# Software-pipelined expert loop: reordered TensorE stages across blocks, with matching changes to the ScalarE, VectorE and load-queue handshakes

A Trainium2 kernel in raw Bass, reviewed for correctness before it was run.

## The reference

~~~python
import numpy as np
import jax
import jax.numpy as jnp
def _softmax(x, axis=-1):
    return jax.nn.softmax(x, axis=axis)
def _gelu(x):
    return jax.nn.gelu(x, approximate=True)
def _silu(x):
    return jax.nn.silu(x)
def _sigmoid(x):
    return jax.nn.sigmoid(x)
def _layernorm(x, axis=-1, eps=1e-05):
    m = jnp.mean(x, axis=axis, keepdims=True)
    v = jnp.var(x, axis=axis, keepdims=True)
    return (x - m) / jnp.sqrt(v + eps)
def _scatter_add(tgt, idx, src, axis=0):
    return tgt.at[idx].add(src)
def _segment_sum(src, seg, n):
    return jax.ops.segment_sum(src, seg, n)
kernel_name = 'mk_gnn_ffn_d1_gnn_r32_6f23ae'
def setup_inputs(seed: int=0):
    np.random.seed(seed)
    _w = jnp.asarray
    def _rec_inputs():
        import jax
        import jax.numpy as jnp
        _gk = jax.random.key(seed)
        x = -0.0002117 + 1 * jax.random.normal(jax.random.fold_in(_gk, 1), (3125, 256), jnp.float32)
        src = jax.random.randint(jax.random.fold_in(_gk, 2), (50000,), 0, 3125, jnp.int32)
        dst = jax.random.randint(jax.random.fold_in(_gk, 3), (50000,), 0, 3125, jnp.int32)
        _o = jnp.argsort(dst, stable=True)
        src = src[_o]
        dst = dst[_o]
        edge_weight = 0.000714719 + 1.00021 * jax.random.normal(jax.random.fold_in(_gk, 12), (50000,), jnp.float32)
        return (x, src, dst, edge_weight)
    x, src, dst, edge_weight = _rec_inputs()
    def _L0_gnn_setup():
        import jax, jax.numpy as jnp
        import numpy as np
        N = 3125
        E = 100000
        D = 256
        LN_EPS = 1e-05
        def _safe(x):
            return jnp.nan_to_num(x, nan=0.0, posinf=0.0, neginf=0.0)
        def _layernorm(h, g, b):
            mu = jnp.mean(h, axis=-1, keepdims=True)
            var = jnp.mean(jnp.square(h - mu), axis=-1, keepdims=True)
            return (h - mu) * jax.lax.rsqrt(var + LN_EPS) * g + b
        def _gcn_conv(h, row, col, ew, dis, W, b):
            xw = h @ W
            norm = dis[row] * ew * dis[col]
            msg = norm[:, None] * xw[row]
            agg = jax.ops.segment_sum(msg, col, num_segments=N)
            agg = agg + (dis * dis)[:, None] * xw
            return agg + b
        key = jax.random.key(seed)
        ks = jax.random.split(key, 8)
        x = jax.random.normal(ks[0], (N, D), dtype=jnp.float32)
        edge_index = jax.random.randint(ks[1], (2, E), 0, N, dtype=jnp.int64)
        edge_weight = jax.random.normal(ks[2], (E,), dtype=jnp.float32)
        s = 1.0 / np.sqrt(D)
        W1 = jax.random.uniform(ks[3], (D, D), jnp.float32, -s, s)
        W2 = jax.random.uniform(ks[4], (D, D), jnp.float32, -s, s)
        b1 = jax.random.uniform(ks[5], (D,), jnp.float32, -s, s)
        b2 = jax.random.uniform(ks[6], (D,), jnp.float32, -s, s)
        ln_g1 = jnp.ones((D,), jnp.float32)
        ln_b1 = jnp.zeros((D,), jnp.float32)
        ln_g2 = jnp.ones((D,), jnp.float32)
        ln_b2 = jnp.zeros((D,), jnp.float32)
        return dict(x=x, edge_index=edge_index, edge_weight=edge_weight, W1=W1, b1=b1, ln_g1=ln_g1, ln_b1=ln_b1, W2=W2, b2=b2, ln_g2=ln_g2, ln_b2=ln_b2)
    _L0_gnn_all = _L0_gnn_setup()
    _L0_gnn_in = {k: v for k, v in _L0_gnn_all.items() if k in ('W1', 'b1', 'ln_g1', 'ln_b1', 'W2', 'b2', 'ln_g2', 'ln_b2')}
    del _L0_gnn_all
    def _L0_ffn_setup():
        import jax, jax.numpy as jnp
        import numpy as np
        B, S, H, F, E, K = (8, 128, 256, 512, 16, 2)
        EPS = 1e-05
        key = jax.random.key(seed)
        ks = jax.random.split(key, 9)
        sc = 0.02
        return {'x': jax.random.normal(ks[0], (B, S, H), dtype=jnp.float32), 'gate_w': jax.random.normal(ks[1], (H, E), dtype=jnp.float32) * sc, 'gate_b': jnp.zeros((E,), dtype=jnp.float32), 'w1': jax.random.normal(ks[2], (E, H, F), dtype=jnp.float32) * sc, 'b1': jnp.zeros((E, F), dtype=jnp.float32), 'w2': jax.random.normal(ks[3], (E, F, H), dtype=jnp.float32) * sc, 'b2': jnp.zeros((E, H), dtype=jnp.float32), 'gamma': jnp.ones((H,), dtype=jnp.float32), 'beta': jnp.zeros((H,), dtype=jnp.float32)}
    _L0_ffn_all = _L0_ffn_setup()
    _L0_ffn_in = {k: v for k, v in _L0_ffn_all.items() if k in ('gate_w', 'gate_b', 'w1', 'b1', 'w2', 'b2', 'gamma', 'beta')}
    del _L0_ffn_all
    return {'x': x, 'src': src, 'dst': dst, 'edge_weight': edge_weight, 'L0_gnn_W1': _L0_gnn_in['W1'], 'L0_gnn_b1': _L0_gnn_in['b1'], 'L0_gnn_ln_g1': _L0_gnn_in['ln_g1'], 'L0_gnn_ln_b1': _L0_gnn_in['ln_b1'], 'L0_gnn_W2': _L0_gnn_in['W2'], 'L0_gnn_b2': _L0_gnn_in['b2'], 'L0_gnn_ln_g2': _L0_gnn_in['ln_g2'], 'L0_gnn_ln_b2': _L0_gnn_in['ln_b2'], 'L0_ffn_gate_w': _L0_ffn_in['gate_w'], 'L0_ffn_gate_b': _L0_ffn_in['gate_b'], 'L0_ffn_w1': _L0_ffn_in['w1'], 'L0_ffn_b1': _L0_ffn_in['b1'], 'L0_ffn_w2': _L0_ffn_in['w2'], 'L0_ffn_b2': _L0_ffn_in['b2'], 'L0_ffn_gamma': _L0_ffn_in['gamma'], 'L0_ffn_beta': _L0_ffn_in['beta']}
def reference(x, src, dst, edge_weight, L0_gnn_W1, L0_gnn_b1, L0_gnn_ln_g1, L0_gnn_ln_b1, L0_gnn_W2, L0_gnn_b2, L0_gnn_ln_g2, L0_gnn_ln_b2, L0_ffn_gate_w, L0_ffn_gate_b, L0_ffn_w1, L0_ffn_b1, L0_ffn_w2, L0_ffn_b2, L0_ffn_gamma, L0_ffn_beta):
    import jax
    import jax.numpy as jnp
    def _L0_gnn_ref(x, edge_index, edge_weight, W1, b1, ln_g1, ln_b1, W2, b2, ln_g2, ln_b2):
        import jax, jax.numpy as jnp
        import numpy as np
        N = 3125
        E = 100000
        D = 256
        LN_EPS = 1e-05
        def _safe(x):
            return jnp.nan_to_num(x, nan=0.0, posinf=0.0, neginf=0.0)
        def _layernorm(h, g, b):
            mu = jnp.mean(h, axis=-1, keepdims=True)
            var = jnp.mean(jnp.square(h - mu), axis=-1, keepdims=True)
            return (h - mu) * jax.lax.rsqrt(var + LN_EPS) * g + b
        def _gcn_conv(h, row, col, ew, dis, W, b):
            xw = h @ W
            norm = dis[row] * ew * dis[col]
            msg = norm[:, None] * xw[row]
            agg = jax.ops.segment_sum(msg, col, num_segments=N)
            agg = agg + (dis * dis)[:, None] * xw
            return agg + b
        row, col = (edge_index[0], edge_index[1])
        h = _safe(x)
        ew = jnp.clip(jnp.abs(_safe(edge_weight.reshape(-1))), 1e-06, None)
        deg = jax.ops.segment_sum(ew, col, num_segments=N) + 1.0
        dis = jax.lax.rsqrt(deg)
        for W, b, g, be in ((W1, b1, ln_g1, ln_b1), (W2, b2, ln_g2, ln_b2)):
            h_res = h
            h = _gcn_conv(h, row, col, ew, dis, W, b)
            h = _safe(h)
            h = _safe(_layernorm(h, g, be))
            h = jax.nn.relu(h)
            h = _safe(h)
            h = _safe(h + h_res)
        return h
    def _L0_ffn_ref(x, gate_w, gate_b, w1, b1, w2, b2, gamma, beta):
        import jax, jax.numpy as jnp
        import numpy as np
        B, S, H, F, E, K = (8, 128, 256, 512, 16, 2)
        EPS = 1e-05
        gate_logits = x @ gate_w + gate_b
        topk_vals, topk_idx = jax.lax.top_k(gate_logits, K)
        topk_w = jax.nn.softmax(topk_vals, axis=-1)
        h = jax.nn.relu(jnp.einsum('bsh,ehf->bsef', x, w1) + b1)
        expert_out = jnp.einsum('bsef,efh->bseh', h, w2) + b2
        sel = jnp.take_along_axis(expert_out, topk_idx[:, :, :, None], axis=2)
        moe = jnp.sum(topk_w[..., None] * sel, axis=2)
        y = x + moe
        mu = jnp.mean(y, axis=-1, keepdims=True)
        var = jnp.var(y, axis=-1, keepdims=True)
        return (y - mu) / jnp.sqrt(var + EPS) * gamma + beta
    edge_index = jnp.stack([src, dst])
    x = x + _L0_gnn_ref(_layernorm(x, axis=-1), edge_index, edge_weight, L0_gnn_W1, L0_gnn_b1, L0_gnn_ln_g1, L0_gnn_ln_b1, L0_gnn_W2, L0_gnn_b2, L0_gnn_ln_g2, L0_gnn_ln_b2)
    x = x + _L0_ffn_ref(_layernorm(x, axis=-1)[None], L0_ffn_gate_w, L0_ffn_gate_b, L0_ffn_w1, L0_ffn_b1, L0_ffn_w2, L0_ffn_b2, L0_ffn_gamma, L0_ffn_beta)[0]
    return x
_drawn_inputs = setup_inputs
def setup_inputs(seed=0):
    import zlib
    import numpy as np
    out = dict(_drawn_inputs(seed))
    spreads = {'L0_gnn_ln_g1': (1.0, 0.2),
     'L0_gnn_ln_b1': (0.0, 0.1),
     'L0_gnn_ln_g2': (1.0, 0.2),
     'L0_gnn_ln_b2': (0.0, 0.1),
     'L0_ffn_gate_b': (0.0, 0.388),
     'L0_ffn_b1': (0.0, 0.8),
     'L0_ffn_b2': (0.0, 0.356),
     'L0_ffn_gamma': (1.0, 0.2),
     'L0_ffn_beta': (0.0, 0.1)}
    factors = {'L0_ffn_w1': 3.011}
    for name, (base, spread) in spreads.items():
        noise = np.random.default_rng([zlib.crc32(name.encode()), seed]).standard_normal(out[name].shape)
        drawn = base * np.exp(spread * noise) if base else spread * noise
        out[name] = jnp.asarray(drawn.astype(out[name].dtype))
    for name, factor in factors.items():
        out[name] = (out[name] * factor).astype(out[name].dtype)
    return out
~~~

## The kernel before

This version passed the check below.

Parts that the change does not touch are left out, as marked.

~~~python
from contextlib import ExitStack
import concourse.bass as bass
from concourse import mybir
F32 = mybir.dt.float32
BF16 = mybir.dt.bfloat16
I32 = mybir.dt.int32
U32 = mybir.dt.uint32
U16 = mybir.dt.uint16
ALU = mybir.AluOpType
ACT = mybir.ActivationFunctionType
AX_X = mybir.AxisListType.X
P = 128
N, D, E = 3125, 256, 50000
EXPERTS, F = 16, 512
EPS = 1e-5
KD, KF = D // P, F // P
NT = -(-N // P)
LAST = N - (NT - 1) * P
ET = -(-E // P)
EFULL = E // P
EREST = E - EFULL * P
EC = -(-ET // P)
GROUP = 8
RING = 2 * GROUP
STEPS = -(-(ET + NT - 1) // RING) * RING
BANKS, BANK = 8, 512
SLOTS, SLOT = BANKS, BANK
UN = 5
BLOCKS = (2 * N + EXPERTS * (P - 1)) // P
ROWS = BLOCKS * P
def program(nc, x, src, dst, edge_weight, gw1, gb1, gg1, gn1, gw2, gb2, gg2, gn2,
            gate_w, gate_b, ew1, eb1, ew2, eb2, gamma, beta, out):
    table = nc.dram_tensor("scaled_rows", (NT * P, D), F32, kind="Internal").ap()
    x1_dram = nc.dram_tensor("after_gnn", (NT * P, D), F32, kind="Internal").ap()
    rows_in = nc.dram_tensor("expert_rows_in", (ROWS, D), F32, kind="Internal").ap()
    rows_out = nc.dram_tensor("expert_rows_out", (ROWS, D), F32, kind="Internal").ap()
    with ExitStack() as outer:
        def sem(name):
            return outer.enter_context(nc.semaphore(name))
        def keep(name, shape, dt=F32):
            return outer.enter_context(nc.sbuf_tensor(name, shape, dt))
# ... lines 42 to 50 left out
        ps = outer.enter_context(nc.psum_tensor("ps", [P, BANKS * BANK], F32))
# ... lines 52 to 55 left out
        with ExitStack() as ctx:
            route(nc, sem, locals(), logits,
                  lambda name, shape, dt=F32: ctx.enter_context(nc.sbuf_tensor(name, shape, dt)))
        experts(nc, sem, locals())
def gnn(nc, sem, g):
# ... lines 61 to 65 left out
    with ExitStack() as ctx:
        def sb(name, shape, dt=F32):
            return ctx.enter_context(nc.sbuf_tensor(name, shape, dt))
# ... lines 69 to 121 left out
        with nc.Block() as block:
# ... lines 123 to 156 left out
            def _(pool):
# ... lines 158 to 160 left out
                pool.memset(xin[:, NT - 1, :], 0.0).then_inc(padded, 1)
                pool.memset(ident[:, :], 0.0).then_inc(consts, 1)
                pool.memset(ones[:, :], 1.0).then_inc(consts, 1)
                pool.memset(ones_f[:, :], 1.0).then_inc(consts, 1)
# ... lines 165 to 183 left out
            def _(dve):
                n = [0]
                def link(ins):
                    n[0] += 1
                    ins.then_inc(v, 1)
                    dve.wait_ge(v, n[0])
                dve.wait_ge(consts, 14)
                dve.wait_ge(edges_in, 16 * 9)
                link(dve.tensor_copy(e_f[:, 0:2, :, :], e_int[:, :, :, :]))
                for c in range(EC):
                    ins = dve.tensor_scalar(before[:, c, :], bounds[:, :], e_f[:, 0, c, P - 1:P], None, ALU.is_gt)
                ins.then_inc(tiles_cmp, 1)
                ew = e_f[:, 2, :, :]
                link(dve.tensor_scalar(bad_e[:, :, :], ew, 0.0, 0.0, ALU.mult, ALU.not_equal))
# ... lines 198 to 202 left out
                link(dve.tensor_scalar(first[0:NT, :], ps_b[0:NT, 0:1], part[0:NT, 0:1], None, ALU.add))
                dve.tensor_scalar(begun[0:NT, :], iota[0:NT, :], first[0:NT, 0:1], None, ALU.is_ge).then_inc(first_ready, 1)
                link(dve.memset(ends_f[:, NT - 1:NT], STEPS))
                link(dve.tensor_tensor(ends_f[:, 0:NT - 1], ps_a[:, 1:NT], iota[:, 1:NT], ALU.add))
# ... lines 207 to 211 left out
                for c in range(EC):
                    ins = dve.tensor_scalar(pick[:, c, :], edge_of[:, :], part[:, c:c + 1], None, ALU.is_equal)
                ins.then_inc(pick_ready, 1)
                link(dve.tensor_copy(node_i[:, :], node_of[:, :]))
                link(dve.tensor_scalar(slot_off[:, :], node_i[:, :], SLOTS - 1, 9, ALU.bitwise_and, ALU.logical_shift_left))
# ... lines 217 to 222 left out
                for t in range(NT):
                    link(dve.bn_stats(stats[:, :], xin[:, t, :]))
                    ins = dve.bn_aggr(mv[:, t, :], stats[:, :])
                    if t < NT - 1:
                        link(ins)
                ins.then_inc(var_ready, 1)
                dve.wait_ge(std_ready, 1)
                link(dve.reciprocal(rstd[:, :], rstd[:, :]))
# ... lines 231 to 243 left out
            def _(pe):
# ... lines 245 to 247 left out
                for c in range(EC):
                    mm = pe.matmul(ps_b[0:NT, 0:1], before[:, c, :], ones[:, 0:1], start=(c == 0), stop=(c == EC - 1))
                mm.then_inc(tiles_sum, 1)
                pe.wait_ge(first_ready, 1)
                pe.matmul(ps_c[:, 0:STEPS], ones[0:NT, :], begun[0:NT, :], start=True, stop=True).then_inc(node_ps, 1)
                pe.wait_ge(pick_ready, 1)
                for k, ps in ((0, ps_d), (1, ps_b), (2, ps_a)):
                    for c in range(EC):
                        mm = pe.matmul(ps[:, 0:STEPS], e_f[:, k, c, :], pick[:, c, :], start=(c == 0), stop=(c == EC - 1))
                mm.then_inc(step_ps, 1)
        ring_free = sem("ring_free")
        s_ready = sem("s_ready")
# ... lines 260 to 263 left out
        def edge_pass(q):
            base = STEPS * q
            width = D if q else 1
            with nc.Block() as block:
                @block.vector
                def _(dve):
                    if q == 0:
                        dve.memset(scratch[:, 0:1], 0.0).then_inc(ring_free, RING)
                    with dve.Fori(0, STEPS // RING) as i:
                        for k in range(RING):
                            if k % GROUP == 0:
                                dve.wait_ge(ring_free, i * RING + (base + k + GROUP))
                            dve.tensor_scalar(smat[:, k, :], iota[:, 0:P], rel[:, bass.ds(i * RING + k, 1)],
                                              wgt[:, bass.ds(i * RING + k, 1)], ALU.is_equal, ALU.mult).then_inc(s_ready, 1)
                if q:
                    @block.gpsimd
                    def _(pool):
                        with pool.Fori(0, STEPS // RING) as i:
                            for k in range(RING):
                                if k % GROUP == 0:
# ... lines 284 to 286 left out
                                    pool.tensor_copy(idx[:, k:k + GROUP],
                                                     src_i[:, bass.ds(i * RING + k, GROUP)]).then_inc(staged, 1)
                                    pool.wait_ge(staged, 2)
                                pool.indirect_dma_start(
# ... lines 291 to 294 left out
                def _(pe):
# ... lines 296 to 298 left out
                    if q == 0:
                        mm.then_inc(slot_free, SLOTS)
                    regs = [pe.alloc_register(f"slot{q}_{k}") for k in range(GROUP)]
                    last = pe.alloc_register(f"last{q}")
                    with pe.Fori(0, STEPS // RING) as i:
                        for k in range(RING):
                            if k % GROUP == 0:
                                pe.reg_load(regs, slot_off[0:1, bass.ds(i * RING + k, GROUP)])
                                pe.reg_load(last, node_next[0:1, bass.ds(i * RING + (k + GROUP - 1), 1)])
                                pe.wait_ge(slot_free, pe.snap(last, min_val=1, max_val=NT) + NT * q)
                            pe.wait_ge(s_ready, i * RING + (base + k + 1))
                            if q:
# ... lines 311 to 316 left out
                def _(act):
                    regs = [act.alloc_register(f"end{q}_{k}") for k in range(GROUP)]
                    for t in range(NT):
# ... lines 320 to 322 left out
                        s = (t % SLOTS) * SLOT
                        act.wait_ge(ring_free, act.snap(regs[t % GROUP], min_val=RING, max_val=RING + STEPS) + base)
                        target = sums[:, t, :] if q else deg[:, t:t + 1]
                        act.activation(target, ps_slot[:, s:s + width], ACT.Copy).then_inc(evac, 1)
                        act.wait_ge(evac, NT * q + t + 1)
                        act.activation(ps_slot[:, s:s + width], zeros[:, 0:width], ACT.Copy).then_inc(slot_free, 1)
        edge_pass(0)
        tv, table_out = sem("table_chain"), sem("table_out")
# ... lines 331 to 354 left out
        def post(q):
# ... lines 356 to 361 left out
            with nc.Block() as block:
                @block.gpsimd
                def _(pool):
                    if layer == 0:
                        pool.memset(scratch[:, 3:4], 0.0).then_inc(turned, 1)
                    with pool.Fori(0, NT // UN) as i:
                        for k in range(UN):
# ... lines 369 to 372 left out
                            pool.tensor_tensor(u[:, :], sums[:, bass.ds(i * UN + k, 1), :].rearrange("p a d -> p (a d)"),
                                               scaled[:, bass.ds(i * UN + k, 1), :].rearrange("p a d -> p (a d)"),
                                               ALU.add).then_inc(u_ready, 1)
                @block.tensor
                def _(pe):
                    with pe.Fori(0, NT // UN) as i:
                        for k in range(UN):
                            pe.wait_ge(u_ready, i * UN + (base + k + 1))
                            for c in range(KD):
                                mm = pe.transpose(ps_a[:, c * P:(c + 1) * P], u[:, c * P:(c + 1) * P], ident[:, :])
                            mm.then_inc(turned, 1)
                            pe.wait_ge(ut_ready, i * UN + (base + k + 1))
                            pe.wait_ge(y_taken, i * UN + (base + k + 1))
                            for c in range(KD):
                                mm = pe.matmul(ps_b[:, 0:D], ut[:, c, :], wmat[:, layer, c, :], start=(c == 0), stop=(c == KD - 1))
                            mm.then_inc(y_ps, 1)
                            if layer:
                                pe.wait_ge(x2_ready, i * UN + (k + 1))
                                for c in range(KD):
                                    mm = pe.transpose(ps_c[:, c * P:(c + 1) * P], x2s[:, c * P:(c + 1) * P], ident[:, :])
                                mm.then_inc(x2_turned, 1)
                                pe.wait_ge(x2t_ready, i * UN + (k + 1))
                                for c in range(KD):
                                    mm = pe.matmul(ps_d[:, 0:EXPERTS], x2t[:, c, :], gwt[:, c, :], start=(c == 0), stop=(c == KD - 1))
                                mm.then_inc(logit_ps, 1)
                @block.scalar
                def _(act):
                    with act.Fori(0, NT // UN) as i:
                        for k in range(UN):
                            act.wait_ge(turned, i * UN + (base + k + 2))
                            act.activation(ut[:, :, :].rearrange("p c q -> p (c q)"), ps_a[:, 0:D], ACT.Copy).then_inc(ut_ready, 1)
                            for j in range(norms):
                                act.wait_ge(var_ready, nstd(i, k, j) - 1)
                                act.activation(small[:, 2:3], small[:, 1:2], ACT.Sqrt, bias=eps[:, 0:1]).then_inc(std_ready, 1)
                            if layer:
                                act.wait_ge(x2_turned, i * UN + (k + 1))
                                act.activation(x2t[:, :, :].rearrange("p c q -> p (c q)"), ps_c[:, 0:D], ACT.Copy).then_inc(x2t_ready, 1)
                @block.vector
                def _(dve):
                    n = [0]
                    def link(ins):
                        n[0] += 1
                        ins.then_inc(v, 1)
                        dve.wait_ge(v, n[0])
                    def tile(a, t):
# ... lines 418 to 420 left out
                    with dve.Fori(0, NT // UN) as i:
                        dve.sem_clear(v)
                        n[0] = 0
                        for k in range(UN):
                            t = i * UN + k
                            dve.wait_ge(y_ps, i * UN + (base + k + 1))
                            ins = dve.scalar_tensor_tensor(y[:, :], ps_b[:, 0:D], dis[:, bass.ds(t, 1)], bias, ALU.mult, ALU.add)
                            ins.then_inc(y_taken, 1)
                            dve.wait_ge(y_taken, i * UN + (base + k + 2))
                            link(dve.tensor_scalar(bad[:, :], y[:, :], 0.0, 0.0, ALU.mult, ALU.not_equal))
# ... lines 431 to 439 left out
                            link(dve.copy_predicated(y[:, :], bad[:, :], zeros[:, 0:D]))
                            link(dve.scalar_tensor_tensor(z[:, :], y[:, :], 0.0, tile(h, t), ALU.max, ALU.add))
                            link(dve.tensor_scalar(bad[:, :], z[:, :], 0.0, 0.0, ALU.mult, ALU.not_equal))
                            link(dve.copy_predicated(z[:, :], bad[:, :], zeros[:, 0:D]))
                            if layer == 0:
                                dve.tensor_copy(tile(h, t), z[:, :])
                                dve.tensor_scalar(tile(scaled, t), z[:, :], dis[:, bass.ds(t, 1)], None,
                                                  ALU.mult).then_inc(tile_done, 1)
                            else:
                                link(dve.tensor_tensor(z[:, :], z[:, :], tile(xin, t), ALU.add))
                                dve.tensor_copy(tile(xin, t), z[:, :]).then_inc(tile_done, 1)
                                link(dve.bn_stats(stats[:, :], z[:, :]))
# ... lines 452 to 458 left out
                                dve.wait_ge(logit_ps, i * UN + (k + 1))
                                dve.tensor_tensor(tile(logits, t), ps_d[:, 0:EXPERTS], gbias[:, :], ALU.add)
                @block.sync
                def _(sp):
# ... lines 463 to 466 left out
                    sp.wait_ge(table_out, 16 * (NT // UN) * (q + 1))
        x2t = sb("x2t", [P, KD, P])
        edge_pass(1)
        post(1)
        edge_pass(2)
        post(2)
def route(nc, sem, g, logits, sb):
    ones, below = g["ones"], g["below"]
    slot_id, top_w, w_off, ps_a, ps_b = g["slot_id"], g["top_w"], g["w_off"], g["ps_a"], g["ps_b"]
    one = [sb(f"one{k}", [P, NT, EXPERTS]) for k in range(2)]
    cand = sb("cand", [P, NT, EXPERTS])
# ... lines 478 to 487 left out
    blk_start = sb("blk_start", [P, EXPERTS])
    bnum = sb("bnum", [P, BLOCKS])
    over = sb("over", [P, BLOCKS, EXPERTS])
    eid_b = sb("eid_b", [P, BLOCKS])
    slot_f = sb("slot_f", [P, 2, NT])
    gap = sb("gap", [P, NT])
# ... lines 494 to 499 left out
    def over_e(a):
        return a.rearrange("p (n e) -> p n e", e=1).to_broadcast(row)
    def over_n(a):
        return a.rearrange("p (n e) -> p n e", n=1).to_broadcast(row)
    with nc.Block() as block:
        @block.gpsimd
        def _(pool):
            pool.iota(eids[:, :], pattern=[[1, EXPERTS]], base=0, channel_multiplier=0,
                      allow_small_or_imprecise_dtypes=True).then_inc(rc, 1)
            pool.iota(bnum[:, :], pattern=[[1, BLOCKS]], base=0, channel_multiplier=0,
                      allow_small_or_imprecise_dtypes=True).then_inc(rc, 1)
            pool.memset(neg[:, :, :], -3.4e38).then_inc(rc, 1)
# ... lines 512 to 526 left out
        def _(dve):
            n = [0]
            def link(ins):
                n[0] += 1
                ins.then_inc(v, 1)
                dve.wait_ge(v, n[0])
            dve.wait_ge(rc, 5)
            for k in range(2):
                link(dve.tensor_reduce(best[:, k, :], logits[:, :, :], AX_X, ALU.max))
                link(dve.tensor_tensor(cand[:, :, :], logits[:, :, :], over_e(best[:, k, :]), ALU.is_equal))
                link(dve.tensor_scalar(cand[:, :, :], cand[:, :, :], -float(EXPERTS), float(EXPERTS), ALU.mult, ALU.add))
                link(dve.tensor_tensor(cand[:, :, :], cand[:, :, :], over_n(eids[:, :]), ALU.add))
                link(dve.tensor_reduce(which[:, k, :], cand[:, :, :], AX_X, ALU.min))
                link(dve.tensor_scalar(which[:, k, :], which[:, k, :], EXPERTS - 1.0, None, ALU.min))
# ... lines 541 to 544 left out
            dve.tensor_tensor(gap[:, :], best[:, 1, :], best[:, 0, :], ALU.subtract).then_inc(gapped, 1)
            link(dve.tensor_tensor(work[:, :, :], one[0][:, :, :], one[1][:, :, :], ALU.add))
            dve.tensor_tensor(both[:, :, :], work[:, :, :], over_e(live[:, :]), ALU.mult).then_inc(ready, 1)
            dve.wait_ge(ex, 1)
            link(dve.tensor_scalar(top_w[:, 0, :], eg[:, :], 1.0, None, ALU.add))
            link(dve.reciprocal(top_w[:, 0, :], top_w[:, 0, :]))
            link(dve.tensor_tensor(top_w[:, 1, :], top_w[:, 0, :], eg[:, :], ALU.mult))
            link(dve.memset(carry[:, 0, :], 0.0))
            dve.wait_ge(counted, 1)
            for t in range(NT):
                link(dve.tensor_tensor(carry[:, t + 1, :], carry[:, t, :], ps_b[:, t * EXPERTS:(t + 1) * EXPERTS], ALU.add))
            link(dve.tensor_scalar(nblk[:, 0, :], carry[:, NT, :], P - 1.0, None, ALU.add))
            link(dve.tensor_copy(count_i[:, :], nblk[:, 0, :]))
            link(dve.tensor_scalar(count_i[:, :], count_i[:, :], 7, None, ALU.logical_shift_right))
            link(dve.tensor_copy(nblk[:, 1, :], count_i[:, :]))
            link(dve.tensor_copy(blk_end[:, :], nblk[:, 1, :]))
            for e in range(1, EXPERTS):
                link(dve.tensor_tensor(blk_end[:, e:e + 1], blk_end[:, e:e + 1], blk_end[:, e - 1:e], ALU.add))
            link(dve.tensor_tensor(blk_start[:, :], blk_end[:, :], nblk[:, 1, :], ALU.subtract))
            link(dve.tensor_scalar(blk_start[:, :], blk_start[:, :], float(P), None, ALU.mult))
            link(dve.tensor_tensor(work[:, :, :], carry[:, 0:NT, :],
                                   ps_a[:, 0:NT * EXPERTS].rearrange("p (n e) -> p n e", e=EXPERTS), ALU.add))
            link(dve.tensor_tensor(work[:, :, :], work[:, :, :], over_n(blk_start[:, :]), ALU.add))
            for k in range(2):
                link(dve.tensor_tensor(cand[:, :, :], work[:, :, :], one[k][:, :, :], ALU.mult))
                link(dve.tensor_reduce(slot_f[:, k, :], cand[:, :, :], AX_X, ALU.add))
            link(dve.tensor_copy(slot_id[:, :, :], slot_f[:, :, :]))
            wide = [P, BLOCKS, EXPERTS]
            link(dve.tensor_tensor(over[:, :, :], bnum[:, :].rearrange("p (b e) -> p b e", e=1).to_broadcast(wide),
                                   blk_end[:, :].rearrange("p (b e) -> p b e", b=1).to_broadcast(wide), ALU.is_ge))
            link(dve.tensor_reduce(eid_b[:, :], over[:, :, :], AX_X, ALU.add))
            link(dve.tensor_scalar(eid_b[:, :], eid_b[:, :], EXPERTS - 1.0, None, ALU.min))
            link(dve.tensor_copy(w_off[:, :], eid_b[:, :]))
def experts(nc, sem, g):
    ident, x2, slot_id, top_w, w_off = g["ident"], g["x2"], g["slot_id"], g["top_w"], g["w_off"]
    rows_in, rows_out, x1_dram, out = g["rows_in"], g["rows_out"], g["x1_dram"], g["out"]
    ps_slot, ps_a, ps_b, ps_c, ps_d = g["ps_slot"], g["ps_a"], g["ps_b"], g["ps_c"], g["ps_d"]
    ring = 4
    with ExitStack() as ctx:
        def sb(name, shape, dt=F32):
            return ctx.enter_context(nc.sbuf_tensor(name, shape, dt))
        with ExitStack() as inner:
            def sbi(name, shape, dt=F32):
                return inner.enter_context(nc.sbuf_tensor(name, shape, dt))
            w1 = sbi("w1", [P, EXPERTS * KD * F])
            w2 = sbi("w2", [P, EXPERTS * KF * D])
            b1r = sbi("b1r", [EXPERTS * KF, P])
            b1t = sbi("b1t", [P, EXPERTS * KF])
            b2b = sbi("b2b", [P, EXPERTS * D])
            xb = sbi("xb", [P, ring, D])
            xt = sbi("xt", [P, 2, KD, P])
            hid = sbi("hid", [P, 2, F])
            hidt = sbi("hidt", [P, 2, KF, P])
            yb = sbi("yb", [P, 2, D])
            scattered, w_in, b_in = sem("scattered"), sem("w_in"), sem("b_in")
            b1_ps, b1_ready = sem("b1_ps"), sem("b1_ready")
            xb_in = [sem(f"xb_in{k}") for k in range(ring)]
            x_turned, xt_ready, h_ps, hid_ready, h_turned, hidt_ready, out_ps, y_ready = (
                sem(n) for n in ("x_turned", "xt_ready", "h_ps", "hid_ready", "h_turned", "hidt_ready", "out_ps", "y_ready"))
            y_out = [sem(f"y_out{k}") for k in range(2)]
            B4 = 4
            with nc.Block() as block:
                @block.gpsimd
                def _(pool):
                    pool.wait_ge(g["zeroed_rows"], 16 * (ROWS // P // 2))
                    for t in range(NT):
                        m = P if t < NT - 1 else LAST
                        for k in range(2):
                            pool.indirect_dma_start(
                                rows_in[:, :], bass.IndirectOffsetOnAxis(ap=slot_id[0:m, k, t:t + 1].bitcast(U32), axis=0),
                                x2[0:m, t, :], None).then_inc(scattered, 16)
                    pool.wait_ge(scattered, 32 * NT)
                @block.sync
                def _(sp):
                    for e in range(EXPERTS):
                        sp.dma_start(w1[:, e * KD * F:(e + 1) * KD * F].rearrange("p (k f) -> p k f", k=KD),
                                     g["ew1"][e].rearrange("(k p) f -> p k f", p=P)).then_inc(w_in, 16)
                    sp.dma_start(b1r[:, :], g["eb1"].rearrange("e (c p) -> (e c) p", p=P)).then_inc(b_in, 16)
                    sp.dma_start(b2b[:, :], g["eb2"].rearrange("(a e) d -> a (e d)", a=1).to_broadcast([P, EXPERTS * D])).then_inc(b_in, 16)
                    for e in range(EXPERTS):
                        sp.dma_start(w2[:, e * KF * D:(e + 1) * KF * D].rearrange("p (k f) -> p k f", k=KF),
                                     g["ew2"][e].rearrange("(k p) f -> p k f", p=P)).then_inc(w_in, 16)
                    sp.wait_ge(scattered, 32 * NT)
                    def load(b, k):
                        sp.dma_start(xb[:, k, :], rows_in[bass.ds(b * P, P), :]).then_inc(xb_in[k], 16)
                    def store(b, k):
                        sp.wait_ge(y_ready, b + 3)
                        sp.dma_start(rows_out[bass.ds(b * P, P), :], yb[:, k % 2, :]).then_inc(y_out[k % 2], 16)
                    for k in range(ring):
                        load(k, k)
                    with sp.Fori(0, BLOCKS // ring - 1) as i:
                        for k in range(ring):
                            sp.wait_ge(x_turned, i * ring + (k + 1 + ring))
                            load(i * ring + (k + ring), k)
                            store(i * ring + k, k)
                    for k in range(ring):
                        store(BLOCKS - ring + k, k)
                    for k in range(2):
                        sp.wait_ge(y_out[k], 16 * (BLOCKS // 2 + 1))
                px, ph, pt, py = ([ps_slot[:, (2 * j + k) * BANK:(2 * j + k) * BANK + w] for k in range(2)]
                                  for j, w in enumerate((D, F, F, D)))
                pb = ps_slot[:, 0:EXPERTS * KF]
                @block.tensor
                def _(pe):
                    pe.wait_ge(b_in, 32)
                    pe.transpose(pb, b1r[:, :], ident[0:EXPERTS * KF, 0:EXPERTS * KF]).then_inc(b1_ps, 1)
                    regs = [pe.alloc_register(f"expert{k}") for k in range(ring)]
                    pe.wait_ge(b1_ready, 1)
                    pe.wait_ge(w_in, 32 * EXPERTS)
                    with pe.Fori(0, BLOCKS // ring) as i:
                        pe.reg_load(regs, w_off[0:1, bass.ds(i * ring, ring)])
                        for k in range(ring):
                            s = k % 2
                            e = pe.snap(regs[k], min_val=0, max_val=EXPERTS - 1)
                            pe.wait_ge(xb_in[k], i * 16 + 16)
                            pe.wait_ge(xt_ready, i * ring + (k + 1))
                            for c in range(KD):
                                mm = pe.transpose(px[s][:, c * P:(c + 1) * P], xb[:, k, c * P:(c + 1) * P], ident[:, :])
                            mm.then_inc(x_turned, 1)
                            pe.wait_ge(xt_ready, i * ring + (k + 3))
                            pe.wait_ge(hid_ready, i * ring + (k + 1))
                            for c in range(KD):
                                mm = pe.matmul(ph[s], xt[:, s, c, :], w1[:, bass.ds(e * (KD * F) + c * F, F)],
                                               start=(c == 0), stop=(c == KD - 1))
                            mm.then_inc(h_ps, 1)
                            pe.wait_ge(hid_ready, i * ring + (k + 3))
                            pe.wait_ge(hidt_ready, i * ring + (k + 1))
                            for c in range(KF):
                                mm = pe.transpose(pt[s][:, c * P:(c + 1) * P], hid[:, s, c * P:(c + 1) * P], ident[:, :])
                            mm.then_inc(h_turned, 1)
                            pe.wait_ge(hidt_ready, i * ring + (k + 3))
                            pe.wait_ge(y_ready, i * ring + (k + 1))
                            for c in range(KF):
                                mm = pe.matmul(py[s], hidt[:, s, c, :], w2[:, bass.ds(e * (KF * D) + c * D, D)],
                                               start=(c == 0), stop=(c == KF - 1))
                            mm.then_inc(out_ps, 1)
                @block.scalar
                def _(act):
                    act.wait_ge(b1_ps, 1)
                    act.activation(b1t[:, :], pb, ACT.Copy).then_inc(b1_ready, 1)
                    act.activation(xt[:, 0, 0, 0:1], ident[:, 0:1], ACT.Copy).then_inc(xt_ready, 2)
                    act.activation(hid[:, 0, 0:1], ident[:, 0:1], ACT.Copy).then_inc(hid_ready, 2)
                    act.wait_ge(xt_ready, 2)
                    act.wait_ge(hid_ready, 2)
                    with act.Fori(0, BLOCKS // ring) as i:
                        for k in range(ring):
                            s = k % 2
                            act.wait_ge(x_turned, i * ring + (k + 1 + ring))
                            act.activation(xt[:, s, :, :].rearrange("p c q -> p (c q)"), px[s], ACT.Copy).then_inc(xt_ready, 1)
                            act.wait_ge(h_ps, i * ring + (k + 1))
                            act.activation(hid[:, s, :], ph[s], ACT.Copy).then_inc(hid_ready, 1)
                @block.vector
                def _(dve):
                    dve.memset(hidt[:, 0, 0, 0:1], 0.0).then_inc(hidt_ready, 2)
                    dve.memset(yb[:, 0, 0:1], 0.0).then_inc(y_ready, 2)
                    dve.memset(hidt[:, 0, 0, 1:2], 0.0).then_inc(x_turned, ring)
                    dve.memset(yb[:, 0, 1:2], 0.0).then_inc(y_out[0], 16)
                    dve.memset(yb[:, 0, 2:3], 0.0).then_inc(y_out[1], 16)
                    dve.wait_ge(y_out[1], 16)
                    dve.wait_ge(b_in, 32)
                    dve.wait_ge(b1_ready, 1)
                    regs = [dve.alloc_register(f"expert_v{k}") for k in range(ring)]
                    with dve.Fori(0, BLOCKS // ring) as i:
                        dve.reg_load(regs, w_off[0:1, bass.ds(i * ring, ring)])
                        for k in range(ring):
                            s = k % 2
                            e = dve.snap(regs[k], min_val=0, max_val=EXPERTS - 1)
                            dve.wait_ge(h_turned, i * ring + (k + 1))
                            for c in range(KF):
                                ins = dve.tensor_scalar(hidt[:, s, c, :], pt[s][:, c * P:(c + 1) * P],
                                                        b1t[:, bass.ds(e * KF + c, 1)], 0.0, ALU.add, ALU.max)
                            ins.then_inc(hidt_ready, 1)
                            dve.wait_ge(y_out[s], i * (16 * ring // 2) + 16 * (k // 2 + 1))
                            dve.wait_ge(out_ps, i * ring + (k + 1))
                            dve.tensor_tensor(yb[:, s, :], py[s], b2b[:, bass.ds(e * D, D)], ALU.add).then_inc(y_ready, 1)
        combine(nc, sem, g, sb)
def combine(nc, sem, g, sb):
    x2, slot_id, top_w, rows_out, x1_dram, out = (g[n] for n in ("x2", "slot_id", "top_w", "rows_out", "x1_dram", "out"))
    ya = sb("ya", [P, UN, 2, D])
    x1t = sb("x1t", [P, UN, D])
    y_sum = sb("y_sum", [P, UN, D])
    res = sb("res", [P, UN, D])
    gam = sb("gam", [P, D])
    bet = sb("bet", [P, D])
    stats = sb("stats2", [P, 6])
    small = sb("small2", [P, 4])
    fetched = [sem(f"fetched{k}") for k in range(UN)]
    x1_in = [sem(f"x1_in{k}") for k in range(UN)]
    stored = [sem(f"stored{k}") for k in range(UN)]
    var_ready, std_ready = sem("var_ready2"), sem("std_ready2")
    padded, gb_in, cv, done = sem("padded2"), sem("gb_in"), sem("combine_chain"), sem("combined")
    with nc.Block() as block:
        @block.gpsimd
        def _(pool):
            pool.memset(ya[:, UN - 1, :, :], 0.0).then_inc(padded, 1)
            pool.wait_ge(padded, 1)
            for t in range(NT):
                m = P if t < NT - 1 else LAST
                if t >= UN:
                    pool.wait_ge(done, t - UN + 1)
                for k in range(2):
                    pool.indirect_dma_start(
                        ya[0:m, t % UN, k, :], None, rows_out[:, :],
                        bass.IndirectOffsetOnAxis(ap=slot_id[0:m, k, t:t + 1].bitcast(U32), axis=0)
                    ).then_inc(fetched[t % UN], 16)
        @block.sync
        def _(sp):
            sp.dma_start(gam[:, :], g["gamma"].rearrange("(a d) -> a d", a=1).to_broadcast([P, D])).then_inc(gb_in, 16)
            sp.dma_start(bet[:, :], g["beta"].rearrange("(a d) -> a d", a=1).to_broadcast([P, D])).then_inc(gb_in, 16)
            for t in range(NT + UN - 1):
                if t < NT:
                    if t >= UN:
                        sp.wait_ge(done, t - UN + 1)
                    sp.dma_start(x1t[:, t % UN, :], x1_dram[t * P:(t + 1) * P, :]).then_inc(x1_in[t % UN], 16)
                d = t - (UN - 1)
                if d >= 0:
                    m = P if d < NT - 1 else LAST
                    sp.wait_ge(done, d + 1)
                    sp.dma_start(out[d * P:d * P + m, :], res[0:m, d % UN, :]).then_inc(stored[d % UN], 16)
            for k in range(UN):
                sp.wait_ge(stored[k], 16 * (NT // UN + 1))
        @block.scalar
        def _(act):
            with act.Fori(0, NT // UN) as i:
                for k in range(UN):
                    act.wait_ge(var_ready, i * UN + (k + 1))
                    act.activation(small[:, 2:3], small[:, 1:2], ACT.Sqrt, bias=g["eps"][:, 0:1]).then_inc(std_ready, 1)
        @block.vector
        def _(dve):
# ... lines 774 to 776 left out
            dve.wait_ge(gb_in, 32)
            with dve.Fori(0, NT // UN) as i:
                dve.sem_clear(cv)
                n = [0]
                def link(ins):
                    n[0] += 1
                    ins.then_inc(cv, 1)
                    dve.wait_ge(cv, n[0])
                for k in range(UN):
                    t = i * UN + k
                    y = y_sum[:, k, :]
                    x2t = x2[:, bass.ds(t, 1), :].rearrange("p a d -> p (a d)")
                    dve.wait_ge(fetched[k], i * 32 + 32)
                    link(dve.scalar_tensor_tensor(y, ya[:, k, 0, :], top_w[:, 0, bass.ds(t, 1)], x2t, ALU.mult, ALU.add))
                    link(dve.scalar_tensor_tensor(y, ya[:, k, 1, :], top_w[:, 1, bass.ds(t, 1)], y, ALU.mult, ALU.add))
                    link(dve.bn_stats(stats[:, :], y))
                    dve.bn_aggr(small[:, 0:2], stats[:, :]).then_inc(var_ready, 1)
# ... lines 794 to 796 left out
                    link(dve.tensor_tensor(y, y, gam[:, :], ALU.mult))
                    link(dve.tensor_tensor(y, y, bet[:, :], ALU.add))
                    dve.wait_ge(x1_in[k], i * 16 + 16)
                    dve.wait_ge(stored[k], i * 16 + 16)
                    dve.tensor_tensor(res[:, k, :], y, x1t[:, k, :], ALU.add).then_inc(done, 1)
_INS = ["x", "src", "dst", "edge_weight", "L0_gnn_W1", "L0_gnn_b1", "L0_gnn_ln_g1", "L0_gnn_ln_b1", "L0_gnn_W2",
        "L0_gnn_b2", "L0_gnn_ln_g2", "L0_gnn_ln_b2", "L0_ffn_gate_w", "L0_ffn_gate_b", "L0_ffn_w1", "L0_ffn_b1",
        "L0_ffn_w2", "L0_ffn_b2", "L0_ffn_gamma", "L0_ffn_beta"]
def kernel(**inputs):
    import numpy as _np
    import concourse.bacc as _bacc
    from concourse import mybir as _mybir
    from concourse.bass_utils import run_bass_kernel_spmd as _run
    nc = _bacc.Bacc("TRN2", target_bir_lowering=False, num_devices=1)
    arrays, args = {}, []
    for name in _INS:
        a = _np.ascontiguousarray(inputs[name])
        arrays[f"in_{name}_dram"] = a
        args.append(nc.dram_tensor(f"in_{name}_dram", a.shape, _mybir.dt.from_np(a.dtype), kind="ExternalInput").ap())
    args.append(nc.dram_tensor("out_0_dram", (N, D), _mybir.dt.float32, kind="ExternalOutput").ap())
    program(nc, *args)
    r = _run(nc, [arrays], core_ids=[0])
    return r.results[0]["out_0_dram"]
~~~

## The change

The expert stage runs 64 blocks of 128 rows through transpose, up-projection, transpose, ReLU and down-projection. The change staggers these stages across neighbouring blocks, so that TensorE issues `up(b + 1)`, `turn_h(b)`, `down(b - 1)` and `turn_x(b + 2)` in one step instead of waiting for each copy of the same block. Prologues and epilogues fill and drain the pipeline on TensorE, ScalarE and VectorE. The priming increments on `x_turned`, `xt_ready`, `hid_ready` and `hidt_ready` are dropped, and the waits are renumbered to plain block counts.

~~~diff
--- before.py
+++ after.py
@@ -633,9 +633,9 @@
                     for k in range(ring):
                         load(k, k)
                     with sp.Fori(0, BLOCKS // ring - 1) as i:
                         for k in range(ring):
-                            sp.wait_ge(x_turned, i * ring + (k + 1 + ring))
+                            sp.wait_ge(x_turned, i * ring + (k + 1))
                             load(i * ring + (k + ring), k)
                             store(i * ring + k, k)
                     for k in range(ring):
                         store(BLOCKS - ring + k, k)
@@ -647,77 +647,115 @@
                 @block.tensor
                 def _(pe):
                     pe.wait_ge(b_in, 32)
                     pe.transpose(pb, b1r[:, :], ident[0:EXPERTS * KF, 0:EXPERTS * KF]).then_inc(b1_ps, 1)
-                    regs = [pe.alloc_register(f"expert{k}") for k in range(ring)]
                     pe.wait_ge(b1_ready, 1)
+                    regs = [pe.alloc_register(f"expert{k}") for k in range(ring + 2)]
+                    def turn_x(b, q, loads):
+                        pe.wait_ge(xb_in[q], loads * 16)
+                        for c in range(KD):
+                            mm = pe.transpose(px[q % 2][:, c * P:(c + 1) * P], xb[:, q, c * P:(c + 1) * P], ident[:, :])
+                        mm.then_inc(x_turned, 1)
+                    def up(b, q, e):
+                        pe.wait_ge(xt_ready, b + 1)
+                        for c in range(KD):
+                            mm = pe.matmul(ph[q % 2], xt[:, q % 2, c, :], w1[:, bass.ds(e * (KD * F) + c * F, F)],
+                                           start=(c == 0), stop=(c == KD - 1))
+                        mm.then_inc(h_ps, 1)
+                    def turn_h(b, q):
+                        pe.wait_ge(hid_ready, b + 1)
+                        for c in range(KF):
+                            mm = pe.transpose(pt[q % 2][:, c * P:(c + 1) * P], hid[:, q % 2, c * P:(c + 1) * P], ident[:, :])
+                        mm.then_inc(h_turned, 1)
+                    def down(b, q, e):
+                        pe.wait_ge(hidt_ready, b + 1)
+                        pe.wait_ge(y_ready, b + 1)
+                        for c in range(KF):
+                            mm = pe.matmul(py[q % 2], hidt[:, q % 2, c, :], w2[:, bass.ds(e * (KF * D) + c * D, D)],
+                                           start=(c == 0), stop=(c == KF - 1))
+                        mm.then_inc(out_ps, 1)
+                    def expert(k):
+                        return pe.snap(regs[k], min_val=0, max_val=EXPERTS - 1)
+                    turn_x(0, 0, 1)
+                    turn_x(1, 1, 1)
                     pe.wait_ge(w_in, 32 * EXPERTS)
-                    with pe.Fori(0, BLOCKS // ring) as i:
-                        pe.reg_load(regs, w_off[0:1, bass.ds(i * ring, ring)])
+                    pe.reg_load(regs[0:3], w_off[0:1, 0:3])
+                    first = [expert(k) for k in range(3)]
+                    up(0, 0, first[0])
+                    up(1, 1, first[1])
+                    turn_h(0, 0)
+                    turn_x(2, 2, 1)
+                    up(2, 2, first[2])
+                    turn_h(1, 1)
+                    down(0, 0, first[0])
+                    turn_x(3, 3, 1)
+                    with pe.Fori(0, BLOCKS // ring - 1) as i:
+                        pe.reg_load(regs, w_off[0:1, bass.ds(i * ring + 1, ring + 2)])
                         for k in range(ring):
-                            s = k % 2
-                            e = pe.snap(regs[k], min_val=0, max_val=EXPERTS - 1)
-                            pe.wait_ge(xb_in[k], i * 16 + 16)
-                            pe.wait_ge(xt_ready, i * ring + (k + 1))
-                            for c in range(KD):
-                                mm = pe.transpose(px[s][:, c * P:(c + 1) * P], xb[:, k, c * P:(c + 1) * P], ident[:, :])
-                            mm.then_inc(x_turned, 1)
-                            pe.wait_ge(xt_ready, i * ring + (k + 3))
-                            pe.wait_ge(hid_ready, i * ring + (k + 1))
-                            for c in range(KD):
-                                mm = pe.matmul(ph[s], xt[:, s, c, :], w1[:, bass.ds(e * (KD * F) + c * F, F)],
-                                               start=(c == 0), stop=(c == KD - 1))
-                            mm.then_inc(h_ps, 1)
-                            pe.wait_ge(hid_ready, i * ring + (k + 3))
-                            pe.wait_ge(hidt_ready, i * ring + (k + 1))
-                            for c in range(KF):
-                                mm = pe.transpose(pt[s][:, c * P:(c + 1) * P], hid[:, s, c * P:(c + 1) * P], ident[:, :])
-                            mm.then_inc(h_turned, 1)
-                            pe.wait_ge(hidt_ready, i * ring + (k + 3))
-                            pe.wait_ge(y_ready, i * ring + (k + 1))
-                            for c in range(KF):
-                                mm = pe.matmul(py[s], hidt[:, s, c, :], w2[:, bass.ds(e * (KF * D) + c * D, D)],
-                                               start=(c == 0), stop=(c == KF - 1))
-                            mm.then_inc(out_ps, 1)
+                            b = i * ring + (2 + k)
+                            up(b + 1, (3 + k) % ring, expert(k + 2))
+                            turn_h(b, (2 + k) % ring)
+                            down(b - 1, (1 + k) % ring, expert(k))
+                            turn_x(b + 2, k, i + 2)
+                    pe.reg_load(regs[0:3], w_off[0:1, BLOCKS - 3:BLOCKS])
+                    last = [expert(k) for k in range(3)]
+                    b = BLOCKS - 2
+                    up(b + 1, (b + 1) % ring, last[2])
+                    turn_h(b, b % ring)
+                    down(b - 1, (b - 1) % ring, last[0])
+                    turn_h(b + 1, (b + 1) % ring)
+                    down(b, b % ring, last[1])
+                    down(b + 1, (b + 1) % ring, last[2])
                 @block.scalar
                 def _(act):
                     act.wait_ge(b1_ps, 1)
                     act.activation(b1t[:, :], pb, ACT.Copy).then_inc(b1_ready, 1)
-                    act.activation(xt[:, 0, 0, 0:1], ident[:, 0:1], ACT.Copy).then_inc(xt_ready, 2)
-                    act.activation(hid[:, 0, 0:1], ident[:, 0:1], ACT.Copy).then_inc(hid_ready, 2)
-                    act.wait_ge(xt_ready, 2)
-                    act.wait_ge(hid_ready, 2)
-                    with act.Fori(0, BLOCKS // ring) as i:
-                        for k in range(ring):
-                            s = k % 2
-                            act.wait_ge(x_turned, i * ring + (k + 1 + ring))
-                            act.activation(xt[:, s, :, :].rearrange("p c q -> p (c q)"), px[s], ACT.Copy).then_inc(xt_ready, 1)
-                            act.wait_ge(h_ps, i * ring + (k + 1))
-                            act.activation(hid[:, s, :], ph[s], ACT.Copy).then_inc(hid_ready, 1)
+                    def copy_x(b, s):
+                        act.wait_ge(x_turned, b + 1)
+                        act.activation(xt[:, s, :, :].rearrange("p c q -> p (c q)"), px[s], ACT.Copy).then_inc(xt_ready, 1)
+                    def copy_h(b, s):
+                        act.wait_ge(h_ps, b + 1)
+                        act.activation(hid[:, s, :], ph[s], ACT.Copy).then_inc(hid_ready, 1)
+                    copy_x(0, 0)
+                    copy_x(1, 1)
+                    copy_h(0, 0)
+                    with act.Fori(0, BLOCKS // 2 - 1) as i:
+                        for k in range(2):
+                            copy_h(i * 2 + (1 + k), (1 + k) % 2)
+                            copy_x(i * 2 + (2 + k), k)
+                    copy_h(BLOCKS - 1, 1)
                 @block.vector
                 def _(dve):
-                    dve.memset(hidt[:, 0, 0, 0:1], 0.0).then_inc(hidt_ready, 2)
                     dve.memset(yb[:, 0, 0:1], 0.0).then_inc(y_ready, 2)
-                    dve.memset(hidt[:, 0, 0, 1:2], 0.0).then_inc(x_turned, ring)
                     dve.memset(yb[:, 0, 1:2], 0.0).then_inc(y_out[0], 16)
                     dve.memset(yb[:, 0, 2:3], 0.0).then_inc(y_out[1], 16)
                     dve.wait_ge(y_out[1], 16)
                     dve.wait_ge(b_in, 32)
                     dve.wait_ge(b1_ready, 1)
-                    regs = [dve.alloc_register(f"expert_v{k}") for k in range(ring)]
-                    with dve.Fori(0, BLOCKS // ring) as i:
-                        dve.reg_load(regs, w_off[0:1, bass.ds(i * ring, ring)])
-                        for k in range(ring):
-                            s = k % 2
-                            e = dve.snap(regs[k], min_val=0, max_val=EXPERTS - 1)
-                            dve.wait_ge(h_turned, i * ring + (k + 1))
-                            for c in range(KF):
-                                ins = dve.tensor_scalar(hidt[:, s, c, :], pt[s][:, c * P:(c + 1) * P],
-                                                        b1t[:, bass.ds(e * KF + c, 1)], 0.0, ALU.add, ALU.max)
-                            ins.then_inc(hidt_ready, 1)
-                            dve.wait_ge(y_out[s], i * (16 * ring // 2) + 16 * (k // 2 + 1))
-                            dve.wait_ge(out_ps, i * ring + (k + 1))
-                            dve.tensor_tensor(yb[:, s, :], py[s], b2b[:, bass.ds(e * D, D)], ALU.add).then_inc(y_ready, 1)
+                    regs = [dve.alloc_register(f"expert_v{k}") for k in range(3)]
+                    def relu_h(b, s, e):
+                        dve.wait_ge(h_turned, b + 1)
+                        for c in range(KF):
+                            ins = dve.tensor_scalar(hidt[:, s, c, :], pt[s][:, c * P:(c + 1) * P],
+                                                    b1t[:, bass.ds(e * KF + c, 1)], 0.0, ALU.add, ALU.max)
+                        ins.then_inc(hidt_ready, 1)
+                    def add_b2(b, s, e, uses):
+                        dve.wait_ge(y_out[s], uses * 16)
+                        dve.wait_ge(out_ps, b + 1)
+                        dve.tensor_tensor(yb[:, s, :], py[s], b2b[:, bass.ds(e * D, D)], ALU.add).then_inc(y_ready, 1)
+                    def expert(k):
+                        return dve.snap(regs[k], min_val=0, max_val=EXPERTS - 1)
+                    dve.reg_load(regs[0:2], w_off[0:1, 0:2])
+                    relu_h(0, 0, expert(0))
+                    relu_h(1, 1, expert(1))
+                    add_b2(0, 0, expert(0), 1)
+                    with dve.Fori(0, BLOCKS // 2 - 1) as i:
+                        dve.reg_load(regs, w_off[0:1, bass.ds(i * 2 + 1, 3)])
+                        for k in range(2):
+                            relu_h(i * 2 + (2 + k), k, expert(k + 1))
+                            add_b2(i * 2 + (1 + k), (1 + k) % 2, expert(k), i + (1 + k))
+                    dve.reg_load(regs[0:1], w_off[0:1, BLOCKS - 1:BLOCKS])
+                    add_b2(BLOCKS - 1, 1, expert(0), BLOCKS // 2)
         combine(nc, sem, g, sb)
 def combine(nc, sem, g, sb):
     x2, slot_id, top_w, rows_out, x1_dram, out = (g[n] for n in ("x2", "slot_id", "top_w", "rows_out", "x1_dram", "out"))
     ya = sb("ya", [P, UN, 2, D])
~~~

## The check

The check is the build for the chip, then a run in the instruction-level simulator with its race detector on. The run must end, and the outputs must be finite and agree with the reference within bounds. The ways it can end:

A. it passes
B. a data race: two accesses to the same memory (SBUF, PSUM or DRAM) that nothing orders, a PSUM bank conflict among them
C. a semaphore race: a wait that different increments can meet, or an increment or clear that is not ordered with a wait and can change what the wait sees
D. deadlock or hang: instructions wait on each other for ever, whether the build finds the cycle, the simulator stops, or the run times out
E. NaN or inf turns up in an output or on the way
F. wrong values: finite, but they differ from the reference by more than the check allows
G. a read of memory that was never written or still holds another tile's data, or an access out of bounds
H. the build refuses the kernel: no space, an operand or instruction that the hardware rules do not allow, or a check of the builder such as low-precision accumulation
I. the chip stops the program with an error

## The review, before the run

The numbers used are `BLOCKS` = 8282 // 128 = 64, `ring` = 4, `KD` = 2 and `KF` = 4. Banks are `px` 0/1, `ph` 2/3, `pt` 4/5 and `py` 6/7.

**Coverage.**
- TensorE: the prologue does x-turns 0–3, ups 0–2, h-turns 0–1 and down 0. Fifteen trips of four add x-turns 4–63, ups 3–62, h-turns 2–61 and downs 1–60. The tail does up 63, h-turns 62–63 and downs 61–63.
- ScalarE: `copy_x` covers 0, 1, then 2–63; `copy_h` covers 0, 1–62, then 63.
- VectorE: `relu_h` covers 0, 1, then 2–63; `add_b2` covers 0, 1–62, then 63.

**Expert indices.** In the TensorE loop `regs[j]` is `w_off[4i+1+j]`. With b = 4i+2+k, `expert(k + 2)` is block b+1 and `expert(k)` is block b−1, as needed. The last load covers 57..62. On VectorE `regs[j]` is `w_off[2i+1+j]`, and the last loop load ends at 63. Each value goes through `snap` after its load.

**PSUM reuse.** The Trainium skill's PSUM page makes bank × quadrant the unit of collision, so each bank needs its reader finished before the next write.
- `px`: `turn_x(b + 2)` follows `up(b + 1)`, which waited `xt_ready` ≥ b+2, so the copy of block b is done.
- `ph`: `up(b + 1)` follows `turn_h(b - 1)`, which waited `hid_ready` ≥ b.
- `pt`: `turn_h(b)` follows `down(b - 2)`, which waited `hidt_ready` ≥ b−1. In the tail, `turn_h(63)` follows `down(61)`.
- `py`: `down(b - 1)` waits `y_ready` ≥ b. With the priming 2, that is `add_b2(b - 3)` finished.
- `pb` shares bank 0 with `px[0]`; `pe.wait_ge(b1_ready, 1)` still stands before the first `turn_x`.

**SBUF reuse.**
- `xt`: `copy_x(b)` comes after `copy_h(b - 1)`, which waited `h_ps` ≥ b, so `up(b - 2)` has finished reading.
- `hid`: `copy_h(b)` waits `h_ps` ≥ b+1. `up(b)` follows `turn_h(b - 2)` on TensorE, and the skill's TensorE page says matmuls complete in program order.
- `hidt`: `relu_h(b)` follows `add_b2(b - 2)`, which waited for `down(b - 2)`.
- `xb`: the load of block b+4 waits `x_turned` ≥ b+1. The constant lost `ring` exactly because the VectorE increment by `ring` was deleted. `turn_x(b + 2, k, i + 2)` reads load number i+2 of slot k, and only one load per slot is in flight.
- `yb`: for block m, `uses` is m//2 + 1 in the prologue, both loop positions and the tail (32 for block 63). The priming 16 plus m//2 stores matches.

**Semaphore ends.** `w_in` reaches 32 × 16 = 512. Each `y_out` reaches 16 + 32 × 16 = 528, which is the final wait. `x_turned`, `xt_ready`, `hid_ready` and `hidt_ready` now each have one incrementing engine, and no wait still assumes the removed priming.

**Deadlock.** ScalarE's order is x0, x1, h0, h1, x2, h2, x3 and so on. `up(2)` needs x2, which comes after h1, which needs `up(1)`; that was already issued. In general `copy_h(b)` needs `up(b)`, issued one step before `up(b + 1)` needs `copy_x(b + 1)`.

On VectorE `add_b2(b)` sits behind `relu_h(b + 1)`, whose h-turn precedes `down(b)`. The load queue blocks in `store(b)` with load b+4 already issued, while `down(b)` needs only x-turns up to b+2. The tail closes the same way: up63, h62, d61, h63, d62, d63.

**Uninitialised data and numerics.** The deleted one-column writes only carried increments; every copy fills its whole slot. The arithmetic is unchanged.

**Least trust.** The `reg_load` calls with 6, 3, 2 and 1 registers at offsets such as `i * ring + 1` deserve the least trust. Counts of 8 and 4, and a single bare register, were used in the passing version. The accesses are in bounds, and nothing shown forbids these counts. Reloading registers and snapping them again after earlier snaps is already normal in the loops that passed.

Chances: A 0.92, B 0.025, C 0.01, D 0.015, E 0.002, F 0.01, G 0.003, H 0.014, I 0.001.
Forecast: A

## The result

The version passed the check.

## Which parts matter

Each of these was run through the same check:

- the change without its part at lines 651 to 680 (from `regs = [pe.alloc_register(f"expert{k}") for k in range(ring)]`) of the kernel before: deadlocked ("DeadlockException: Deadlock detected! / simulate(): machine quiescent with 12 timeline(s) still parked — deadlock: /   core 0 I-4112: parked on DeviceAcquire { device: Engine { engine: PE, component: WAIT_STAGE }, role: OTHER, parts: DeviceParts { mask: 65535, mode: 0 } }")
- the change without its part at lines 685 to 700 (from `act.activation(xt[:, 0, 0, 0:1], ident[:, 0:1], ACT.Copy).then_inc(xt_`) of the kernel before: failed with a data race ("RaceCondition: Single-core race (core 0) / WRITE(xb) without proper synchronization with prior op WRITE(xb) that updates xb_in0 to 16, but this WRITE only waited on xb_in0 >= 0. Both are SDMA packets (numbered per (queue, engine) ring, over the whole run, in the order their producers registered them): prior is packets on HWDGE queue of SP (qSPDynamicHW) engines 0,1,2,3,4,5,6,7,8,9,10,11,12,13,14,15 (#102 on engine 0); current is packets on HWDGE queue of SP (qSPDynamicHW) engines 0,1,2,3,4,5,6,7,8,9,10,11,12,13,14,15 (#106 on engine 0): same ring (engine")
- the change without its part at lines 706 to 719 (from `regs = [dve.alloc_register(f"expert_v{k}") for k in range(ring)]`) of the kernel before: passed the check

## Why

The change drops four priming increments and renumbers or removes every wait that counted on them. It holds because both halves were done together. On each engine the new order puts the previous reader's wait ahead of the next write.

**`xb` and the load queue.** `sp.wait_ge(x_turned, i * ring + (k + 1))` lets the load of block b+4 start once block b has been turned. `turn_x` itself waits `pe.wait_ge(xb_in[q], loads * 16)`. One load per slot is therefore in flight, and the chain reaches back to the previous write.

The run without lines 685 to 700 decides this. That range holds the old ScalarE code and also VectorE's old `dve.memset(hidt[:, 0, 0, 1:2], 0.0).then_inc(x_turned, ring)`. With it back, `x_turned` gets 4 from nothing, so the load of block 4 need not wait for any turn. The tool reported a `WRITE(xb)` against a prior one on `xb_in0`, where the later write "only waited on xb_in0 >= 0".

The opposite slip is leaving `+ ring` in the load wait with the priming gone. The load of block 4 would wait for `x_turned` ≥ 5. `turn_x(4)` is the fifth turn and waits for that load, so the two would deadlock (not run).

**The first pass through `xt`.** In the old TensorE loop, `pe.wait_ge(xt_ready, i * ring + (k + 1))` stands before the x transposes and their `mm.then_inc(x_turned, 1)`. On the first trip it asks for 1. In the new ScalarE code, `copy_x(0, 0)` waits `act.wait_ge(x_turned, b + 1)` before its own increment of `xt_ready`. The run that kept the old TensorE loop deadlocked. By the code, TensorE waits for `xt_ready` while ScalarE waits for `x_turned`. The printed message names a PE wait stage but not this semaphore. The new `turn_x` has no `xt_ready` wait.

**PSUM banks.** For `px`, `turn_x(b + 2)` follows `up(b + 1)`, which waited `xt_ready` ≥ b+2. For `ph`, `up(b + 1)` follows `turn_h(b - 1)`, which waited `hid_ready` ≥ b. For `pt`, `turn_h(b)` follows `down(b - 2)`, which waited `hidt_ready` ≥ b−1. For `py`, `pe.wait_ge(y_ready, b + 1)` inside `down`, with the 2 still primed, puts `add_b2(b - 2)` before `down(b)`. The wait in `up(b)`, one step earlier, already covers the copy of block b; moving `turn_x(b + 2)` ahead of `up(b)` would let it overwrite a `px` bank whose copy nothing had waited for (not run).

**`hid` and `hidt`.** `copy_h(b)` waits for `up(b)`, which TensorE issues after `turn_h(b - 2)`, the last reader of that half of `hid`. `relu_h(b)` follows `add_b2(b - 2)`, which waited for `down(b - 2)`.

**Expert numbers.** The TensorE loop loads `w_off` from `i * ring + 1`. `expert(k + 2)` is then block b+1 and `expert(k)` is block b−1. An index off by one could give finite wrong values (not run).

**VectorE's new order.** The run that kept the old VectorE loop, `relu` then `add` for each block, passed. Correctness under this check does not need the stagger there: TensorE reaches `down(b)` without waiting for `relu_h(b + 1)`, since `turn_h(b + 1)` waits only for `hid_ready`, and the counts of `hidt_ready` and `y_ready` are the same.

The evidence does not settle whether the change is faster, since no timing is shown. It does not test the load-queue wait or any single bank ordering alone.

## On a chip

The pass says nothing about speed on a chip; the code shows only that more independent work stands between dependent TensorE stages. Reuse of `hid` relies on matmuls finishing in program order, which the Trainium skill's page "TensorE: Matmul & The Clock Gate" states for the chip. No chip run is shown.

## The review in hindsight

The review was right, and the deciding step was matching the deleted priming to the waits. It said the load constant "lost `ring` exactly because the VectorE increment by `ring` was deleted", and that "no wait still assumes the removed priming". Two of the runs with a part left out broke exactly that match, one with the priming back and the load wait renumbered, the other with the priming gone and TensorE's old waits kept.

The bank-by-bank list named, for each reuse, which wait on TensorE covered it. That is what allowed several explicit waits to disappear safely.

The place it trusted least, `reg_load` with 6, 3, 2 and 1 registers at offsets such as `i * ring + 1`, turned out to be accepted and correct. The review gave a refused build 0.014 and said that nothing shown forbade these counts, which was a fair reading. The review did not separate what the new VectorE order is needed for; the run with the old loop shows the check passes either way.

## What to carry to other kernels

When a pipelining change removes a priming increment, list every wait on that semaphore on every engine, the DMA queue included, and renumber them together. A leftover primer lets a wait pass early and became a race here; a leftover wait that counted on a primer became a deadlock. When explicit waits vanish from an in-order engine, find for each reused bank the earlier wait on that engine which already covers the old reader.
